# A change to a kernel

A Trainium2 kernel in raw Bass. Each change is traced through the code before it is run; then its result is given, and at the end why.

## The inputs

The reference program's inputs, by name, type and shape:

~~~text
x: float32 [16, 512, 256]
adj: float32 [512, 512]
L0_gnn_Wq: float32 [256, 256]
L0_gnn_Wk: float32 [256, 256]
L0_gnn_Wv: float32 [256, 256]
L1_gnn_weight: float32 [256, 256]
L1_gnn_bias: float32 [256]
L2_gnn_w3_w: float32 [256, 512]
L2_gnn_w3_b: float32 [256]
L2_gnn_u3_w: float32 [256, 256]
L2_gnn_u3_b: float32 [256]
L2_gnn_w4_w: float32 [256, 512]
L2_gnn_w4_b: float32 [256]
L2_gnn_w5_w: float32 [256, 512]
L2_gnn_w5_b: float32 [256]
L2_gnn_u5_w: float32 [256, 256]
L2_gnn_u5_b: float32 [256]
L3_gnn_Wq: float32 [256, 256]
L3_gnn_bq: float32 [256]
L3_gnn_Wk: float32 [256, 256]
L3_gnn_bk: float32 [256]
L3_gnn_Wv: float32 [256, 256]
L3_gnn_bv: float32 [256]
L3_gnn_Wo: float32 [256, 256]
L3_gnn_bo: float32 [256]
~~~

## The kernel

This version passes the check below. Parts that the changes do not touch are left out, as marked.

~~~python
import numpy as np
from contextlib import ExitStack
import concourse.bass as bass
from concourse import mybir
F32 = mybir.dt.float32
F32R = mybir.dt.float32r
ALU = mybir.AluOpType
ACT = mybir.ActivationFunctionType
AX = mybir.AxisListType
P = 128
LANES = 2
STEPS = 3
HEADS = 8
EPS = 1e-5
NEG = 1.0e9
def gnn_stack(nc, x, adj, wq0, wk0, wv0, w1, b1, w3, bw3, u3, bu3, w4, bw4, w5, bw5, u5, bu5,
              wq, bq, wk, bk, wv, bv, wo, bo, out):
    B, N, D = x.shape
    NT = N // P
    DT = D // P
    ITERS = B // LANES
    HD = D // HEADS
    PAIRS = HEADS // 2
    HEADJOBS = LANES * HEADS
    QT = NT * HEADJOBS
    UNIT = 2 * DT * N
    LT = (NT - 1) * HEADJOBS
    RING = 3 * NT
    assert NT * D == DT * N and HD == 32 and N == 512 and D == 256
    xv = x.rearrange("(i l) (t p) d -> l i p t d", l=LANES, p=P)
    ov = out.rearrange("(i l) (t p) d -> l i p t d", l=LANES, p=P)
    with ExitStack() as ctx:
        def sb(name, shape, dt=F32):
            return ctx.enter_context(nc.sbuf_tensor(name, shape, dt))
        def sem(name):
            return ctx.enter_context(nc.semaphore(name))
        def sems(name, n=LANES):
            return [sem(f"{name}{k}") for k in range(n)]
# ... lines 39 to 42 left out
        W = {n: sb(f"W_{n}", [P, 2, DT, D], F32R) for n in wnames}
# ... lines 44 to 60 left out
        rstd = sb("rstd", [P, LANES, NT])
        rsd = sb("rsd", [P, LANES, NT])
        ssq = sb("ssq", [P, LANES, NT])
        rnorm = sb("rnorm", [P, LANES, NT])
        nmax = sb("nmax", [P, RING])
        esum = sb("esum", [P, RING])
        rsum = sb("rsum", [P, RING])
        fa = sb("fa", [P, RING * N])
        ra = sb("ra", [P, 11 * UNIT - N], F32R)
        pt_whole = sb("pt_whole", [P, N])
        def fview(word, a, b):
            return fa[:, word:word + a * b].rearrange("p (a b) -> p a b", a=a)
        def rview(unit, a, b, units=1):
            return ra[:, unit * UNIT:(unit + units) * UNIT].rearrange("p (s a b) -> p s a b", a=a, b=b)
        def f32(v):
            return v.bitcast(F32)
        H, L = 0, 1
        XNS = [rview(0, NT, D), rview(1, NT, D)]
        HTS = [rview(2, DT, N), rview(3, DT, N)]
        AB = [rview(4, DT, N), rview(5, DT, N)]
        UB = [rview(8, DT, N), rview(9, DT, N)]
        RELH = [ra[:, (2 + l) * UNIT:(3 + l) * UNIT].rearrange("p (a b) -> p a b", a=NT) for l in range(2)]
        RELL = [ra[:, (4 + l) * UNIT:(5 + l) * UNIT].rearrange("p (a b) -> p a b", a=NT) for l in range(2)]
        STK = rview(0, 2, N, units=2)
        SRC = [rview(2, 4, N, units=2), rview(4, 4, N, units=2)]
        VP = ra[:, 6 * UNIT:8 * UNIT].rearrange("p (a e c) -> p a e c", e=2, c=P)
        X3T = rview(8, DT, N)
        PT = ra[:, 9 * UNIT:].rearrange("p (s b) -> p s b", b=N)
        REL = [fview(0, NT, N), fview(NT * N, NT, N)]
        XS = [fview(0, NT, D), fview(NT * N, NT, D)]
        hT = [fview(0, DT, N), fview(DT * N, DT, N)]
        tr, tz, thv = [fview((2 + k) * DT * N, DT, N) for k in range(3)]
        SC = fview(0, RING, N)
        XIN = [fview(2 * NT * N + l * NT * D, NT, D) for l in range(LANES)]
        assert (HEADJOBS - 2) % 3 == 2
        ps = ctx.enter_context(nc.psum_tensor("ps", [P, 8, N], F32))
        def pair(b):
            return ps[:, b:b + 2, :]
        Y = (6, 4)
        QK = ((2, 3, 4, 5), (3, 2, 3, 2))
        QK_AFTER = {1: 0, 3: 1, 5: 2, 7: 3}
        def natural(b):
            return ps[:, b:b + 2, :].rearrange("p b (t d) -> p (b t) d", d=D)
        adj_in = sem("adj_loaded"); w0_in = sem("layer_0_weights_loaded"); w2_in = sem("layer_2_weights_loaded")
        w3_in = sem("other_weights_loaded"); c_dve = sem("dve_chain")
        VIA_PSUM = ["g0", "wv0", "w4", "wd", "w5", "u3", "u5"]
        WT_BANK = [4, 5, 6, 7, 0, 1, 2]
        DIRECT = ["w1", "wk", "wv", "wo", "wq"]
        s_act = sem("setup_act"); s_dve = sem("setup_dve"); s_pe = sem("setup_pe"); s_pool = sem("setup_pool")
        NW, ND = len(VIA_PSUM), len(DIRECT)
        adjT_ps, wt_ps, flag_ps, crow_ps = 0, NT, NT + NW, NT + NW + 1
        adjT_h, wt_h, lo_sum, wd_h = 0, NT, NT + NW, NT + NW + 1
        deg, adjT_l, w2_sum, wt_l = 0, 1, 1 + NT, 1 + NT + 4
        lo_flag, flag, bv_r, biases = [wt_l + NW + k for k in range(4)]
        consts, deg_r, wq_s, wd_l, mask_r, vp_zero = 0, 5, 6, 7, 7 + ND, 8 + ND
        x_in = sems("x_loaded"); out_done = sems("out_stored")
        xT_ps = sems("xT_ps"); xT_h = sems("xT_h"); xT_l = sems("xT_l")
        xs_h = sems("x_split_h"); xs_l = sems("x_split")
        y_ps = sems("y_ps"); y_h = sems("y_h"); y_l = sems("y_l")
        s_ps = sems("gram_ps"); rel_f = sems("rel_masked"); rel_h = sems("rel_h"); rel_l = sems("rel_l")
        sq_f = sems("rel_squared"); sq_s = sems("squares_summed"); ssq_ps = sems("ssq_ps")
        ssq_c = sems("ssq_copied"); rn_r = sems("rnorm_ready")
        u_ps = sems("u_ps"); u_h = sems("u_h"); u_l = sems("u_l"); o_ps = sems("o_ps")
        ln_v = sems("ln_var"); ln_r = sems("ln_rstd")
        x1s_f = sems("x1_scaled"); x1_r = sems("x1_ready"); x1s_h = sems("x1s_h"); x1s_l = sems("x1s_l"); xb_r = sems("x1_plus_bias")
        t_ps = sems("t_ps"); t_h = sems("t_h"); t_l = sems("t_l"); o1_ps = sems("o1_ps")
        x2_r = sems("x2_ready")
        hT_ps = sems("hT_ps"); hT_h = sems("hT_h")
        h_f = sems("h_ready"); hT_l = sems("hT_l")
        xn_h = sems("hn_h"); xn_l = sems("hn_l")
        tp_ps = sems("hn_ps")
        a_ps = sem("a_ps"); a_h = sem("a_h"); a_l = sem("a_l")
        r_ps = sem("r_ps"); r_t = sem("r_tanh"); z_ps = sem("z_ps"); z_t = sem("z_tanh")
        v_ps = sem("hv_ps"); v_t = sem("hv_tanh"); rh_l = sem("rh_l")
        x3_r = sems("x3_ready"); x3_ps = sems("x3T_ps"); x3_h = sems("x3T_h"); x3_l = sems("x3T_l")
        qk_ps = sems("qk_ps"); qk_h = sems("qk_h"); qk_l = sems("qk_l")
        vv_ps = sems("v_ps"); vv_h = sems("v_h"); vv_l = sems("v_l")
        stk = sems("stacked", 4)
        sc_ps = sem("score_ps"); ttr = sem("score_masked"); ex = sem("score_exp"); nrm = sem("prob_ready")
        rs_r = sem("row_sum_inverted")
        pt_ps = sem("probT_ps"); pt_h = sem("probT_h"); pt_l = sem("probT_l"); pv = sem("pv_done")
        ot_l = sem("ot_l")
        yo_ps = sems("attn_out_ps"); yo_r = sems("attn_out_read"); xc_r = sems("x3_plus_const")
        x4_r = sems("x4_ready")
        CHAIN = 48 + 8
        W3_LOADS = 4 + 8 + 7 + 2
        gates = {"dve": sem("dve_gate"), "pool": sem("pool_gate"), "sp": sem("sp_gate")}
        def settle(eng, who):
            eng.sem_inc(gates[who], 1)
# ... lines 150 to 158 left out
        def _(sp):
            def rows(ap):
                return ap.rearrange("(t p) d -> p t d", p=P)
# ... lines 162 to 182 left out
            with sp.Fori(0, ITERS) as it:
                for n in range(HEADJOBS):
                    l, h, slot = n // HEADS, n % HEADS, n % 4
                    if h % 4 == 0:
                        sp.wait_ge(qk_l[l], it * 4 + (h // 4 * 2 + 2))
                        settle(sp, "sp")
                    if n >= 4:
# ... lines 190 to 204 left out
        def _(gp):
# ... lines 206 to 214 left out
            def load_x(l, i, k):
                settle(gp, "pool")
                gp.dma_start(XIN[l], xv[l][i]).then_inc(x_in[l], 16)
            def split_x(l, k):
                gp.wait_ge(x_in[l], 16 * k + 16)
                settle(gp, "pool")
                nc.gpsimd.tensor_scalar(XNS[l][:, H], XIN[l], 1.0, 1.0, ALU.mult, ALU.mult).then_inc(xs_h[l], 1)
                gp.wait_ge(xs_h[l], k + 1)
                nc.gpsimd.tensor_tensor(XNS[l][:, L], XIN[l], f32(XNS[l][:, H]), ALU.subtract).then_inc(xs_l[l], 1)
# ... lines 224 to 230 left out
            for k, name in enumerate(DIRECT):
                gp.wait_ge(s_act, wd_h + k + 1)
                nc.gpsimd.tensor_tensor((Wo if name == "wo" else W[name])[:, L], direct[name],
                                        f32((Wo if name == "wo" else W[name])[:, H]), ALU.subtract).then_inc(s_pool, 1)
            gp.wait_ge(s_pool, wd_l + ND)
            gp.wait_ge(s_pe, crow_ps + 1)
# ... lines 237 to 239 left out
            with gp.Fori(0, ITERS) as it:
                def rstd_of(l, k):
                    gp.wait_ge(ln_v[l], it * 4 + (k + 1))
                    nc.gpsimd.tensor_tensor(rstd[:, l, :], veps[:, l, :], mhalf[:, 0:NT],
                                            ALU.pow).then_inc(ln_r[l], 1)
                def squares(l):
                    gp.wait_ge(sq_f[l], it + 1)
                    for t in range(1, NT):
                        nc.gpsimd.tensor_tensor(REL[l][:, 0], REL[l][:, 0], REL[l][:, t],
                                                ALU.add).then_inc(sq_s[l], 1)
                        if t < NT - 1:
                            gp.wait_ge(sq_s[l], it * (NT - 1) + t)
                def rnorm_of(l):
                    gp.wait_ge(ssq_c[l], it + 1)
                    nc.gpsimd.tensor_tensor(rnorm[:, l, :], ssq[:, l, :], mhalf[:, 0:NT],
                                            ALU.pow).then_inc(rn_r[l], 1)
                def add_row(l, row, signal):
                    for t in range(NT):
                        ins = nc.gpsimd.tensor_tensor(xn[:, l, t], xn[:, l, t], row[:, :], ALU.add)
                    ins.then_inc(signal[l], 1)
# ... lines 260 to 271 left out
                rstd_of(0, 2)
                for n in range(HEADJOBS):
                    for c in range(0, NT, 2):
                        gp.wait_ge(ex, it * QT + (n * NT + c + 2))
# ... lines 276 to 287 left out
                    if 2 <= n < 2 + NT:
                        if n == 2:
                            gp.wait_ge(x3_ps[0], it + 1)
                        nc.gpsimd.tensor_tensor(xn[:, 0, n - 2], xn[:, 0, n - 2], crow[:, :],
                                                ALU.add).then_inc(xc_r[0], 1)
                    if HEADS <= n < HEADS + NT:
                        if n == HEADS:
                            gp.wait_ge(x3_ps[1], it + 1)
                        nc.gpsimd.tensor_tensor(xn[:, 1, n - HEADS], xn[:, 1, n - HEADS], crow[:, :],
                                                ALU.add).then_inc(xc_r[1], 1)
# ... lines 298 to 305 left out
        def _(act):
            def copy(dst, src):
                return nc.scalar.copy(dst, src)
            def xT_hi(l, k):
                act.wait_ge(xT_ps[l], k + 1)
                copy(HTS[l][:, H], pair(4 * l)).then_inc(xT_h[l], 1)
            def y_hi(l, k):
                act.wait_ge(y_ps[l], k + 1)
                copy(AB[l][:, H], pair(Y[l])).then_inc(y_h[l], 1)
            for t in range(NT):
                act.wait_ge(s_pe, adjT_ps + t + 1)
# ... lines 317 to 325 left out
            for name in DIRECT:
                if name == "wq":
                    act.wait_ge(s_pool, wq_s + 1)
                copy((Wo if name == "wo" else W[name])[:, H], direct[name]).then_inc(s_act, 1)
            for l in range(LANES):
                y_hi(l, 0)
# ... lines 332 to 334 left out
            with act.Fori(0, ITERS) as it:
                v = it + 1
                def hi(dst, src, ready, signal, value=None):
                    act.wait_ge(ready, v if value is None else value)
                    copy(dst, src).then_inc(signal, 1)
                def hi_tiles(dst, b, ready, signal):
                    for o in range(DT):
                        hi(dst[:, H, o], ps[:, b + o], ready, signal, it * DT + (o + 1))
                def enter(l, b):
                    hi(HTS[l][:, H], pair(b), hT_ps[l], hT_h[l])
                    act.wait_ge(hT_l[l], it * 3 + 1)
                    copy(hT[l], pair(b)).then_inc(h_f[l], 1)
                def rel_hi(l):
                    for c in range(2):
                        t = slice(2 * c, 2 * c + 2)
                        hi(RELH[l][:, t], REL[l][:, t], rel_f[l], rel_h[l], it * 2 + (c + 1))
                def x1s_hi(l):
                    for c in range(2):
                        t = slice(2 * c, 2 * c + 2)
                        hi(XNS[l][:, H, t], XS[l][:, t], x1s_f[l], x1s_h[l], it * 2 + (c + 1))
                def square(l):
                    act.wait_ge(rel_l[l], v)
                    nc.scalar.activation(REL[l][:, :, :], REL[l][:, :, :], ACT.Square).then_inc(sq_f[l], 1)
# ... lines 358 to 366 left out
                hi_tiles(AB[1], 4, t_ps[1], t_h[1])
                hi(XNS[0][:, H], xn[:, 0], x2_r[0], xn_h[0])
                enter(0, 2)
                for j in range(STEPS):
                    for l in range(LANES):
                        m = it * 6 + (j * 2 + l + 1)
                        o = 1 - l
                        hi(AB[0][:, H], pair(0), a_ps, a_h, m)
                        if j + l > 0 and not (l == 1 and j == STEPS - 1):
                            hi(HTS[o][:, H], hT[o], h_f[o], hT_h[o], it * 4 + (j + 1 + l))
                        if j + l > 0 and not (l == 1 and j == STEPS - 1):
                            hi(XNS[o][:, H], natural(6), tp_ps[o], xn_h[o], it * 3 + (j + l))
                        act.wait_ge(r_ps, m)
                        for d in range(DT):
                            ins = nc.scalar.activation(tr[:, d], ps[:, 2 + d], ACT.Tanh,
                                                       bias=cols[:, BR, d:d + 1], scale=0.5)
                        ins.then_inc(r_t, 1)
                        if l == 0 and j == 0:
                            hi(XNS[1][:, H], xn[:, 1], x2_r[1], xn_h[1])
                            enter(1, 6)
                        act.wait_ge(z_ps, m)
                        for d in range(DT):
                            ins = nc.scalar.activation(tz[:, d], ps[:, 2 + d], ACT.Tanh,
                                                       bias=cols[:, BZ, d:d + 1], scale=0.5)
                        ins.then_inc(z_t, 1)
                        if l == 1 and j == STEPS - 1:
                            hi(X3T[:, H], pair(0), x3_ps[0], x3_h[0])
                        act.wait_ge(v_ps, m)
                        for d in range(DT):
                            ins = nc.scalar.activation(thv[:, d], ps[:, 4 + d], ACT.Tanh,
                                                       bias=cols[:, BH, d:d + 1])
                        ins.then_inc(v_t, 1)
                def qk_hi(l, i):
                    d, k = i // 2, i % 2
                    act.wait_ge(qk_ps[l], it * 4 + (i + 1))
                    nc.scalar.activation(SRC[l][:, d, 2 * k], ps[:, QK[l][i]], ACT.Identity,
                                         bias=cols[:, (BQ, BK)[k], d:d + 1]).then_inc(qk_h[l], 1)
                def v_hi(l, b):
                    act.wait_ge(s_pool, vp_zero + 1)
                    act.wait_ge(vv_ps[l], v)
                    src = natural(b).rearrange("p t (j e c) -> p (t j) e c", e=2, c=HD)
                    copy(VP[:, :, 0, 0:HD], src[:, :, 0])
                    copy(VP[:, :, 1, 2 * HD:3 * HD], src[:, :, 1]).then_inc(vv_h[l], 1)
                for i in range(4):
                    qk_hi(0, i)
                for n in range(-2, HEADJOBS + 1):
                    def prob_hi(q):
                        if 0 <= n < HEADJOBS:
                            if n > 0:
                                act.wait_ge(pv, it * QT + ((n - 1) * NT + q + 1))
                            hi(PT[:, 2 * q + H] if q < NT - 1 else pt_whole[:, :], ps[:, 4 + q], pt_ps, pt_h, it * QT + (n * NT + q + 1))
                    def exponentials(q):
                        if n + 2 < HEADJOBS:
                            g = ((n + 2) * NT + q) % RING
                            act.wait_ge(ttr, it * QT + ((n + 2) * NT + q + 1 + 2))
                            nc.scalar.activation(SC[:, g], SC[:, g], ACT.Exp, bias=nmax[:, g:g + 1], scale=-1.0,
                                                 accum_out=esum[:, g:g + 1]).then_inc(ex, 1)
                    prob_hi(0)
                    prob_hi(1)
                    exponentials(0)
                    if n - 1 in QK_AFTER:
                        qk_hi(1, QK_AFTER[n - 1])
                    prob_hi(2)
                    exponentials(1)
                    if n == -2:
                        v_hi(0, 2)
                    if n == 0:
                        hi(X3T[:, H], pair(2), x3_ps[1], x3_h[1])
                    prob_hi(3)
                    exponentials(2)
                    exponentials(3)
                    if n == HEADS:
                        v_hi(1, 0)
                for l in range(LANES):
                    xT_hi(l, it + 1)
                for l in range(LANES):
                    y_hi(l, it + 1)
        @block.vector
        def _(dve):
            TT, STT, TS = nc.vector.tensor_tensor, nc.vector.scalar_tensor_tensor, nc.vector.tensor_scalar
            steps = [0]
            def prep(ins):
                steps[0] += 1
                ins.then_inc(c_dve, 1)
            def settled():
                dve.wait_ge(c_dve, steps[0])
            def xT_lo(l, k):
                dve.wait_ge(xT_h[l], k + 1)
                TT(HTS[l][:, L], pair(4 * l), f32(HTS[l][:, H]), ALU.subtract).then_inc(xT_l[l], 1)
            def y_lo(l, k):
                dve.wait_ge(y_h[l], k + 1)
                TT(AB[l][:, L], pair(Y[l]), f32(AB[l][:, H]), ALU.subtract).then_inc(y_l[l], 1)
            dve.wait_ge(adj_in, 16)
            prep(nc.vector.reduce_sum(dtmp[:, 0, :], adj_n[:, :, :], AX.X))
            settled()
            TS(dtmp[:, 1, :], dtmp[:, 0, :], 1.2e-38, None, ALU.max).then_inc(s_dve, 1)
            for t in range(NT):
                dve.wait_ge(s_act, adjT_h + t + 1)
                TT(adjT[:, L, t], ps[:, t, :], f32(adjT[:, H, t]), ALU.subtract).then_inc(s_dve, 1)
            dve.wait_ge(w2_in, 16 * 5)
            prep(TT(st4[:, :, 0:D], st4[:, :, 0:D], st4[:, :, D:2 * D], ALU.add))
            prep(TT(st3[:, :, 0:D], st3[:, :, 0:D], st3[:, :, D:2 * D], ALU.add))
            settled()
            dve.sem_inc(s_dve, 1)
            TT(st3[:, :, 0:D], st3[:, :, 0:D], st4[:, :, 0:D], ALU.subtract).then_inc(s_dve, 1)
            TT(st5[:, :, 0:D], st5[:, :, 0:D], st5[:, :, D:2 * D], ALU.add).then_inc(s_dve, 1)
            TS(stu5, stu5, 0.5, None, ALU.mult).then_inc(s_dve, 1)
# ... lines 474 to 506 left out
            with dve.Fori(0, ITERS) as it:
                v = it + 1
                done = [0]
                def link(ins):
                    done[0] += 1
                    ins.then_inc(c_dve, 1)
                    dve.wait_ge(c_dve, it * CHAIN + (steps[0] + done[0]))
                def lo(dst, src, hi, wait_sem, value, signal):
                    dve.wait_ge(wait_sem, value)
                    TT(dst, src, f32(hi), ALU.subtract).then_inc(signal, 1)
                def lo_tile(dst, b, o, ready, signal):
                    lo(dst[:, L, o], ps[:, b + o], dst[:, H, o], ready, it * DT + (o + 1), signal)
                def statistics(l):
                    for t in range(NT):
                        ins = nc.vector.bn_stats(stats[:, l, t, :], xn[:, l, t, :])
                    link(ins)
                    settle(dve, "dve")
                    for t in range(NT):
                        ins = nc.vector.bn_aggr(mv[:, l, t, :], stats[:, l, t, :])
                    link(ins)
                    TS(veps[:, l, :], mv[:, l, :, 1], EPS, None, ALU.add).then_inc(ln_v[l], 1)
                def normalize(l, k, signal):
                    dve.wait_ge(ln_r[l], it * 4 + (k + 1))
                    if k == 0:
                        link(TT(rsd[:, l, :], rstd[:, l, :], dinv[:, :], ALU.mult))
                        for t in range(NT):
                            ins = TS(XS[l][:, t], xn[:, l, t], mv[:, l, t, 0:1], rsd[:, l, t:t + 1],
                                     ALU.subtract, ALU.mult)
                            if t % 2:
                                ins.then_inc(x1s_f[l], 1)
                        for c in range(2):
                            t = slice(2 * c, 2 * c + 2)
                            lo(XNS[l][:, L, t], XS[l][:, t], XNS[l][:, H, t], x1s_h[l], it * 2 + (c + 1), x1s_l[l])
                    for t in range(NT):
                        ins = TS(xn[:, l, t], xn[:, l, t], mv[:, l, t, 0:1], rstd[:, l, t:t + 1],
                                 ALU.subtract, ALU.mult)
                    ins.then_inc(signal[l], 1)
                def residual(l, b, scale, x):
                    for t in range(NT):
                        ins = STT(xn[:, l, t], natural(b)[:, t], scale[:, t:t + 1], x[:, t],
                                  ALU.mult, ALU.add)
                    link(ins)
                def rel_of(l):
                    dve.wait_ge(s_ps[l], v)
                    for c in range(2):
                        t = slice(2 * c, 2 * c + 2)
                        TT(REL[l][:, t], pair(4 * l + 2 * c), adj_n[:, t], ALU.mult).then_inc(rel_f[l], 1)
                    for c in range(2):
                        t = slice(2 * c, 2 * c + 2)
                        dve.wait_ge(rel_h[l], it * 2 + (c + 1))
                        ins = TT(RELL[l][:, t], REL[l][:, t], f32(RELH[l][:, t]), ALU.subtract)
                    ins.then_inc(rel_l[l], 1)
                def norms(l):
                    dve.wait_ge(ssq_ps[l], v)
                    nc.vector.tensor_copy(ssq[:, l, :], ps[:, 4 * l, 0:NT]).then_inc(ssq_c[l], 1)
                def after_layer_0(l):
                    dve.wait_ge(rn_r[l], v)
                    dve.wait_ge(o_ps[l], v)
                    dve.wait_ge(out_done[l], it * 16 + 16)
                    dve.wait_ge(s_pool, wd_l + ND)
                    residual(l, 4 * l + 2, rnorm[:, l], XIN[l])
                    statistics(l)
                def after_layer_1(l):
                    dve.wait_ge(o1_ps[l], v)
                    dve.wait_ge(xb_r[l], v)
                    residual(l, 4 * l + 2, dinv, xn[:, l])
                    if l == 1:
                        enter_layer_2(0, 2)
                    statistics(l)
                def enter_layer_2(l, b):
                    dve.wait_ge(hT_h[l], it * 3 + 1)
                    TT(HTS[l][:, L], pair(b), f32(HTS[l][:, H]), ALU.subtract).then_inc(hT_l[l], 1)
                rel_of(0)
                rel_of(1)
                lo_tile(UB[0], 0, 0, u_h[0], u_l[0])
                lo_tile(UB[0], 0, 1, u_h[0], u_l[0])
                lo_tile(UB[1], 4, 0, u_h[1], u_l[1])
                norms(0)
                after_layer_0(0)
                lo_tile(UB[1], 4, 1, u_h[1], u_l[1])
                normalize(0, 0, x1_r)
                norms(1)
                after_layer_0(1)
                lo_tile(AB[0], 0, 0, t_h[0], t_l[0])
                lo_tile(AB[0], 0, 1, t_h[0], t_l[0])
                normalize(1, 0, x1_r)
                after_layer_1(0)
                lo_tile(AB[1], 4, 0, t_h[1], t_l[1])
                lo_tile(AB[1], 4, 1, t_h[1], t_l[1])
                normalize(0, 1, x2_r)
                lo(XNS[0][:, L], xn[:, 0], XNS[0][:, H], xn_h[0], it * 3 + 1, xn_l[0])
                after_layer_1(1)
                def after_layer_2(l, count):
                    dve.wait_ge(tp_ps[l], count)
                    link(TT(xn[:, l], natural(6), xn[:, l], ALU.add))
                    statistics(l)
                def qk_lo(l, i):
                    d, k = i // 2, i % 2
                    dve.wait_ge(qk_h[l], it * 4 + (i + 1))
                    STT(SRC[l][:, d, 2 * k + L], ps[:, QK[l][i]], cols[:, (BQ, BK)[k], d:d + 1],
                        f32(SRC[l][:, d, 2 * k]), ALU.add, ALU.subtract).then_inc(qk_l[l], 1)
                for j in range(STEPS):
                    for l in range(LANES):
                        m = it * 6 + (j * 2 + l + 1)
                        o = 1 - l
                        last = l == 1 and j == STEPS - 1
                        lo(AB[0][:, L], pair(0), AB[0][:, H], a_h, m, a_l)
                        if j + l == 0:
                            normalize(1, 1, x2_r)
                        if j + l > 0 and not last:
                            lo(HTS[o][:, L], hT[o], HTS[o][:, H], hT_h[o], it * 3 + (j + 1 + l), hT_l[o])
                            lo(XNS[o][:, L], natural(6), XNS[o][:, H], xn_h[o], it * 3 + (j + 1 + l), xn_l[o])
                        if last:
                            after_layer_2(0, it * 3 + 3)
                        dve.wait_ge(r_t, m)
                        if j == 0:
                            dve.wait_ge(h_f[l], it * 4 + 1)
                        link(STT(tr, tr, 1.0, hT[l], ALU.add, ALU.mult))
                        link(nc.vector.tensor_copy(AB[1][:, H], tr))
                        TT(AB[1][:, L], tr, f32(AB[1][:, H]), ALU.subtract).then_inc(rh_l, 1)
                        if l == 0 and j == 0:
                            lo(XNS[1][:, L], xn[:, 1], XNS[1][:, H], xn_h[1], it * 3 + 1, xn_l[1])
                            enter_layer_2(1, 6)
                        if last:
                            normalize(0, 2, x3_r)
                            lo(X3T[:, L], pair(0), X3T[:, H], x3_h[0], v, x3_l[0])
                        dve.wait_ge(v_t, m + 1)
                        link(TT(thv, thv, hT[l], ALU.subtract))
                        dve.wait_ge(z_t, m + 1)
                        link(STT(tz, tz, 1.0, thv, ALU.add, ALU.mult))
                        if last:
                            qk_lo(0, 0)
                            qk_lo(0, 1)
                        STT(hT[l], tz, 0.5, hT[l], ALU.mult, ALU.add).then_inc(h_f[l], 1)
                def v_lo(l, b):
                    dve.wait_ge(vv_h[l], v)
                    src = natural(b).rearrange("p t (j e c) -> p (t j) e c", e=2, c=HD)
                    TT(VP[:, :, 0, HD:2 * HD], src[:, :, 0], f32(VP[:, :, 0, 0:HD]), ALU.subtract)
                    TT(VP[:, :, 1, 3 * HD:4 * HD], src[:, :, 1], f32(VP[:, :, 1, 2 * HD:3 * HD]),
                       ALU.subtract).then_inc(vv_l[l], 1)
                def after_layer_3(l):
                    dve.wait_ge(yo_ps[l], v)
                    dve.wait_ge(xc_r[l], it * NT + NT)
                    TT(xn[:, l], natural(2), xn[:, l], ALU.add).then_inc(yo_r[l], 1)
                qk_lo(0, 2)
                qk_lo(0, 3)
                dve.wait_ge(s_pool, mask_r + 1)
                for n in range(-2, HEADJOBS + 1):
                    def masked(q):
                        if n + 2 < HEADJOBS:
                            g = ((n + 2) * NT + q) % RING
                            dve.wait_ge(sc_ps, it * QT + ((n + 2) * NT + q + 1))
                            if n >= 1 and q == 0:
                                dve.wait_ge(pt_ps, it * QT + n * NT)
                            settle(dve, "dve")
                            nc.vector.tensor_tensor_reduce(
                                out=SC[:, g], in0=ps[:, ((n + 2) * NT + q) % 2], in1=mask[:, q], scale=-1.0,
                                scalar=3.0e38, op0=ALU.add, op1=ALU.min, accum_out=nmax[:, g:g + 1]
                            ).then_inc(ttr, 1)
                    def prob_lo(q):
                        if 0 <= n < HEADJOBS:
                            lo(PT[:, 2 * q + L], ps[:, 4 + q], PT[:, 2 * q + H], pt_h, it * QT + (n * NT + q + 1), pt_l)
                    masked(0)
                    masked(1)
                    if n == -1:
                        v_lo(0, 2)
                        normalize(1, 2, x3_r)
                    if n == 0:
                        lo(X3T[:, L], pair(2), X3T[:, H], x3_h[1], v, x3_l[1])
                    prob_lo(0)
                    if n - 1 in QK_AFTER:
                        qk_lo(1, QK_AFTER[n - 1])
                    masked(2)
                    prob_lo(1)
                    masked(3)
                    prob_lo(2)
                    if n == -2:
                        after_layer_2(1, it * 3 + 3)
                    if n >= 2 and n % 2 == 0:
                        pr = n // 2 - 1
                        tile, k = (pr % PAIRS) // 2, 2 * (pr % 2)
                        dst, src = SRC[pr // PAIRS], ps[:, 2 + pr % 2]
                        dve.wait_ge(pv, it * QT + n * NT)
                        link(nc.vector.tensor_copy(dst[:, tile, k + H], src))
                        TT(dst[:, tile, k + L], src, f32(dst[:, tile, k + H]), ALU.subtract).then_inc(ot_l, 1)
                    if n == HEADS:
                        v_lo(1, 0)
                        after_layer_3(0)
                        dve.wait_ge(yo_r[0], v)
                        statistics(0)
                    if n == HEADS + 1:
                        normalize(0, 3, x4_r)
                for l in range(LANES):
                    xT_lo(l, it + 1)
                after_layer_3(1)
                dve.wait_ge(yo_r[1], v)
                statistics(1)
                y_lo(0, it + 1)
                normalize(1, 3, x4_r)
                y_lo(1, it + 1)
                assert done[0] == CHAIN, done
        @block.tensor
        def _(pe):
            mm = nc.tensor.matmul
            def mm3(dst, w_h, w_l, m_h, m_l, first, last):
                mm(dst, w_h, m_h, start=first, stop=False)
                mm(dst, w_l, m_h, start=False, stop=False)
                return mm(dst, w_h, m_l, start=False, stop=last)
            def through(b, w, src, first=True, last=True, again=False, lo_ready=None):
                for o in range(DT):
                    c = slice(o * P, (o + 1) * P)
                    for d in range(DT):
                        mm(ps[:, b + o, :], w[:, H, d, c], src[:, H, d], start=first and d == 0, stop=False,
                           skip_group_check=again)
                        mm(ps[:, b + o, :], w[:, L, d, c], src[:, H, d], start=False, stop=False,
# ... lines 722 to 724 left out
                for o in range(DT):
                    for d in range(DT):
                        ins = mm(ps[:, b + o, :], w[:, H, d, o * P:(o + 1) * P], src[:, L, d], start=False,
                                 stop=last and d == DT - 1, skip_group_check=again)
                return ins
            def gather(b, xs, mh, ml, o):
                c = slice(o * P, (o + 1) * P)
                for t in range(NT):
                    ins = mm3(ps[:, b + o, :], xs[:, H, t, c], xs[:, L, t, c], mh[:, t], ml[:, t],
                              t == 0, t == NT - 1)
                return ins
# ... lines 736 to 755 left out
                def hi_part(t):
                    for d in range(DT):
                        c = slice(t * P, (t + 1) * P)
                        mm(dst[:, t], src[:, H, d, c], w[:, H, d], start=d == 0, stop=False)
                        mm(dst[:, t], src[:, H, d, c], w[:, L, d], start=False, stop=False)
                def lo_part(t):
                    for d in range(DT):
                        ins = mm(dst[:, t], src[:, L, d, t * P:(t + 1) * P], w[:, H, d], start=False,
                                 stop=d == DT - 1)
                    return ins
# ... lines 766 to 775 left out
            def transpose_nodes(b, src):
                for d in range(DT):
                    for t in range(NT):
                        ins = nc.tensor.transpose(ps[:, b + d, t * P:(t + 1) * P], src[:, t, d * P:(d + 1) * P],
                                                  ident[:, :])
                return ins
            def transpose_features(b, src):
                dst = natural(b)
                for t in range(NT):
                    for d in range(DT):
                        ins = nc.tensor.transpose(dst[:, t, d * P:(d + 1) * P], src[:, d, t * P:(t + 1) * P],
                                                  ident[:, :])
                return ins
# ... lines 789 to 811 left out
            def x_transposed(l, k):
                pe.wait_ge(x_in[l], 16 * k + 16)
                transpose_nodes(4 * l, XIN[l]).then_inc(xT_ps[l], 1)
            def y_of(l, k):
                pe.wait_ge(xT_l[l], k + 1)
                through(Y[l], W["g0"], HTS[l]).then_inc(y_ps[l], 1)
# ... lines 818 to 831 left out
            with pe.Fori(0, ITERS) as it:
                v = it + 1
                def gram(l):
                    pe.wait_ge(y_l[l], v)
                    for t in range(NT):
                        c = slice(t * P, (t + 1) * P)
                        for d in range(DT):
                            ins = mm3(ps[:, 4 * l + t, :], HTS[l][:, H, d, c], HTS[l][:, L, d, c],
                                      AB[l][:, H, d], AB[l][:, L, d], d == 0, d == DT - 1)
                    ins.then_inc(s_ps[l], 1)
                def u_of(l, o):
                    if o == 0:
                        pe.wait_ge(rel_l[l], v)
                        pe.wait_ge(xs_l[l], v)
                    gather(4 * l, XNS[l], RELH[l], RELL[l], o).then_inc(u_ps[l], 1)
                def out_0(l):
                    pe.wait_ge(u_l[l], it * DT + DT)
                    pe.wait_ge(sq_s[l], it * (NT - 1) + (NT - 1))
                    for t in range(NT):
                        ins = mm(ps[:, 4 * l, t:t + 1], REL[l][:, 0, t * P:(t + 1) * P], ones1[:, :],
                                 start=True, stop=True)
                    ins.then_inc(ssq_ps[l], 1)
                    to_natural(4 * l + 2, UB[l], W["wv0"]).then_inc(o_ps[l], 1)
                def t_of(l):
                    pe.wait_ge(x1s_h[l], it * 2 + 2)
                    gather_adj(4 * l, XNS[l], (x1s_l[l], it * 2 + 2), t_ps[l])
                def out_1(l):
                    pe.wait_ge(s_pool, wd_l + ND)
                    pe.wait_ge(t_h[l], it * DT + DT)
                    to_natural(4 * l + 2, AB[l], W["w1"], (t_l[l], it * DT + DT)).then_inc(o1_ps[l], 1)
                def h_transposed(l, b):
                    pe.wait_ge(x2_r[l], v)
                    transpose_nodes(b, xn[:, l]).then_inc(hT_ps[l], 1)
# ... lines 865 to 876 left out
                h_transposed(0, 2)
                def x3_transposed(l, b):
                    pe.wait_ge(x3_r[l], v)
                    transpose_nodes(b, xn[:, l]).then_inc(x3_ps[l], 1)
                for j in range(STEPS):
                    for l in range(LANES):
# ... lines 883 to 897 left out
                        through(2, W["w4"], AB[0], first=False, lo_ready=(a_l, m)).then_inc(r_ps, 1)
                        pe.wait_ge(v_t, m)
                        through(4, W["w5"], AB[0], last=False)
                        if l == 0 and j == 0:
                            h_transposed(1, 6)
                        pe.wait_ge(r_t, m)
                        through(2, W["wd"], AB[0], first=False, again=True).then_inc(z_ps, 1)
                        if l == 1 and j == STEPS - 1:
                            x3_transposed(0, 0)
                        pe.wait_ge(rh_l, m)
                        through(4, W["u5"], AB[1], first=False).then_inc(v_ps, 1)
                def qk_of(l, i):
                    w = W[("wq", "wk")[i % 2]]
                    c = slice(i // 2 * P, (i // 2 + 1) * P)
                    dst = ps[:, QK[l][i], :]
                    for d in range(DT):
                        mm(dst, w[:, H, d, c], X3T[:, H, d], start=d == 0, stop=False)
                        mm(dst, w[:, L, d, c], X3T[:, H, d], start=False, stop=False)
                    pe.wait_ge(x3_l[l], v)
                    for d in range(DT):
                        ins = mm(dst, w[:, H, d, c], X3T[:, L, d], start=False, stop=d == DT - 1)
                    ins.then_inc(qk_ps[l], 1)
                pe.wait_ge(x3_h[0], v)
                pe.wait_ge(z_t, it * 6 + 7)
                qk_of(0, 0)
                qk_of(0, 1)
                pe.wait_ge(v_t, it * 6 + 7)
                qk_of(0, 2)
                qk_of(0, 3)
                pe.wait_ge(qk_l[0], it * 4 + 2)
                to_natural(2, X3T, W["wv"]).then_inc(vv_ps[0], 1)
                pe.wait_ge(h_f[1], it * 4 + 4)
                transpose_features(6, hT[1]).then_inc(tp_ps[1], 1)
                for n in range(-2, HEADJOBS + 1):
                    if 0 <= n < HEADJOBS:
                        pe.wait_ge(nrm, it * QT + (n + 1) * NT)
                    s = n - 1
                    pr = s // 2
                    if n >= 1:
                        if n == 1:
                            pe.wait_ge(x3_l[1], v)
                        if s in (2, 4, 6):
                            pe.wait_ge(qk_l[1], it * 4 + s // 2)
                        if s % 2 == 0 and pr % PAIRS >= 2:
                            pe.wait_ge(ot_l, it * (HEADJOBS // 2) + (pr - 1))
                        if s == HEADS:
                            pe.wait_ge(yo_r[0], v)
                            pe.wait_ge(vv_l[1], v)
                    if n == HEADS + 1:
                        pe.wait_ge(vv_l[1], v)
                    for k in range(NT):
                        if n >= 1 and k < NT - 1:
                            pe.wait_ge(pt_l, it * LT + (s * (NT - 1) + k + 1))
                        elif n >= 1:
                            pe.wait_ge(pt_h, it * QT + (s + 1) * NT)
                        if n == 0 and k == 0:
                            pe.wait_ge(qk_l[0], it * 4 + 4)
                        if n == 0 and k == 2:
                            pe.wait_ge(ln_v[1], it * 4 + 3)
                        if 0 <= n < HEADJOBS:
                            for q in range(NT):
                                ins = nc.tensor.transpose(ps[:, 4 + k, q * P:(q + 1) * P],
                                                          SC[:, (n * NT + q) % RING, k * P:(k + 1) * P],
                                                          ident[:, :])
                            ins.then_inc(pt_ps, 1)
                        if n >= 1:
                            w = VP[:, k * PAIRS + pr % PAIRS, s % 2, :]
                            dst = ps[:, 2 + pr % 2, :]
                            if k < NT - 1:
                                mm(dst, w, PT[:, 2 * k + H], start=s % 2 == 0 and k == 0, stop=False)
                                mm(dst, w, PT[:, 2 * k + L], start=False, stop=False).then_inc(pv, 1)
                            else:
                                mm(dst, f32(w), pt_whole[:, :], start=False, stop=s % 2 == 1).then_inc(pv, 1)
                        if n == 0 and k == 2:
                            pe.wait_ge(vv_l[0], v)
                            x3_transposed(1, 2)
                        if n + 2 < HEADJOBS:
                            g = (n + 2) * NT + k
                            if k == 0:
                                slot = (n + 2) % 4
                                pe.wait_ge(stk[slot], it * (64 * HEADJOBS // 4) + 64 * ((n + 2) // 4 + 1))
                            pe.wait_ge(ttr, it * QT + (g + 1))
                            mm(ps[:, g % 2, :], STK[:, slot, 0, k * P:(k + 1) * P], STK[:, slot, 1, :],
                               start=True, stop=True).then_inc(sc_ps, 1)
                    if n in QK_AFTER:
                        i = QK_AFTER[n]
                        if i > 0:
                            pe.wait_ge(ot_l, it * (HEADJOBS // 2) + i)
                        qk_of(1, i)
                    if n == HEADS:
                        pe.wait_ge(ttr, it * QT + ((n + 3) * NT + 2))
                        to_natural(0, X3T, W["wv"]).then_inc(vv_ps[1], 1)
                    if n == HEADJOBS:
                        pe.wait_ge(ttr, it * QT + (QT + 2))
                        for l in range(LANES):
                            x_transposed(l, it + 1)
                    if n == HEADS or n == HEADJOBS:
                        l = n // HEADS - 1
                        pe.wait_ge(ot_l, it * (HEADJOBS // 2) + n // 2)
                        if l == 0:
                            pe.wait_ge(qk_l[1], it * 4 + 4)
                        dst = natural(2)
                        for t in range(NT):
                            c = slice(t * P, (t + 1) * P)
                            for pr in range(PAIRS):
                                k = 2 * (pr % 2)
                                ins = mm3(dst[:, t], SRC[l][:, pr // 2, k + H, c], SRC[l][:, pr // 2, k + L, c],
                                          Wo[:, H, pr], Wo[:, L, pr], pr == 0, pr == PAIRS - 1)
                        ins.then_inc(yo_ps[l], 1)
                for l in range(LANES):
                    y_of(l, it + 1)
_INS = ["x", "adj", "L0_gnn_Wq", "L0_gnn_Wk", "L0_gnn_Wv", "L1_gnn_weight", "L1_gnn_bias",
        "L2_gnn_w3_w", "L2_gnn_w3_b", "L2_gnn_u3_w", "L2_gnn_u3_b", "L2_gnn_w4_w", "L2_gnn_w4_b",
        "L2_gnn_w5_w", "L2_gnn_w5_b", "L2_gnn_u5_w", "L2_gnn_u5_b",
        "L3_gnn_Wq", "L3_gnn_bq", "L3_gnn_Wk", "L3_gnn_bk", "L3_gnn_Wv", "L3_gnn_bv", "L3_gnn_Wo", "L3_gnn_bo"]
def kernel(**inputs):
    import concourse.bacc as bacc
    from concourse.bass_utils import run_bass_kernel_spmd
    nc = bacc.Bacc("TRN2", target_bir_lowering=False, num_devices=1)
    arrays, args = {}, []
    for name in _INS:
        a = np.ascontiguousarray(inputs[name])
        arrays[f"in_{name}"] = a
        args.append(nc.dram_tensor(f"in_{name}", a.shape, mybir.dt.from_np(a.dtype), kind="ExternalInput").ap())
    shape = tuple(inputs["x"].shape)
    args.append(nc.dram_tensor("out_0", shape, F32, kind="ExternalOutput").ap())
    gnn_stack(nc, *args)
# ... lines 1025 to 1027 left out
~~~

## The check

Each version is built for the chip and then run in the instruction-level simulator with its race detector on. The run must end, and the outputs must be finite and agree with the reference within bounds. A version can fail by a data race, a semaphore race, a deadlock, NaN or inf, wrong values, a read of memory that it has not written, or a refusal by the build. The simulator fills memory that was never written with NaN and refuses most reads of bytes that still belong to an earlier tile.

## Change 1, to the kernel above

~~~diff
--- before.py
+++ after.py
@@ -97,8 +97,8 @@
         def pair(b):
             return ps[:, b:b + 2, :]
         Y = (6, 4)
-        QK = ((2, 3, 4, 5), (3, 2, 3, 2))
-        QK_AFTER = {1: 0, 3: 1, 5: 2, 7: 3}
+        QK = ((2, 3, 4, 5), (3, 3, 2, 3))
+        QK_AFTER = {0: 0, 1: 1, 3: 2, 5: 3}
         def natural(b):
             return ps[:, b:b + 2, :].rearrange("p b (t d) -> p (b t) d", d=D)
         adj_in = sem("adj_loaded"); w0_in = sem("layer_0_weights_loaded"); w2_in = sem("layer_2_weights_loaded")
@@ -431,7 +431,7 @@
                     if n == -2:
                         v_hi(0, 2)
                     if n == 0:
-                        hi(X3T[:, H], pair(2), x3_ps[1], x3_h[1])
+                        hi(X3T[:, H], pair(6), x3_ps[1], x3_h[1])
                     prob_hi(3)
                     exponentials(2)
                     exponentials(3)
@@ -570,8 +570,6 @@
                     dve.wait_ge(o1_ps[l], v)
                     dve.wait_ge(xb_r[l], v)
                     residual(l, 4 * l + 2, dinv, xn[:, l])
-                    if l == 1:
-                        enter_layer_2(0, 2)
                     statistics(l)
                 def enter_layer_2(l, b):
                     dve.wait_ge(hT_h[l], it * 3 + 1)
@@ -595,6 +593,7 @@
                 lo_tile(AB[1], 4, 1, t_h[1], t_l[1])
                 normalize(0, 1, x2_r)
                 lo(XNS[0][:, L], xn[:, 0], XNS[0][:, H], xn_h[0], it * 3 + 1, xn_l[0])
+                enter_layer_2(0, 2)
                 after_layer_1(1)
                 def after_layer_2(l, count):
                     dve.wait_ge(tp_ps[l], count)
@@ -672,7 +671,7 @@
                         v_lo(0, 2)
                         normalize(1, 2, x3_r)
                     if n == 0:
-                        lo(X3T[:, L], pair(2), X3T[:, H], x3_h[1], v, x3_l[1])
+                        lo(X3T[:, L], pair(6), X3T[:, H], x3_h[1], v, x3_l[1])
                     prob_lo(0)
                     if n - 1 in QK_AFTER:
                         qk_lo(1, QK_AFTER[n - 1])
@@ -934,10 +933,8 @@
                     s = n - 1
                     pr = s // 2
                     if n >= 1:
-                        if n == 1:
-                            pe.wait_ge(x3_l[1], v)
                         if s in (2, 4, 6):
-                            pe.wait_ge(qk_l[1], it * 4 + s // 2)
+                            pe.wait_ge(qk_l[1], it * 4 + (s // 2 + 1))
                         if s % 2 == 0 and pr % PAIRS >= 2:
                             pe.wait_ge(ot_l, it * (HEADJOBS // 2) + (pr - 1))
                         if s == HEADS:
@@ -953,7 +950,8 @@
                         if n == 0 and k == 0:
                             pe.wait_ge(qk_l[0], it * 4 + 4)
                         if n == 0 and k == 2:
-                            pe.wait_ge(ln_v[1], it * 4 + 3)
+                            x3_transposed(1, 6)
+                            pe.wait_ge(x3_l[1], v)
                         if 0 <= n < HEADJOBS:
                             for q in range(NT):
                                 ins = nc.tensor.transpose(ps[:, 4 + k, q * P:(q + 1) * P],
@@ -968,9 +966,6 @@
                                 mm(dst, w, PT[:, 2 * k + L], start=False, stop=False).then_inc(pv, 1)
                             else:
                                 mm(dst, f32(w), pt_whole[:, :], start=False, stop=s % 2 == 1).then_inc(pv, 1)
-                        if n == 0 and k == 2:
-                            pe.wait_ge(vv_l[0], v)
-                            x3_transposed(1, 2)
                         if n + 2 < HEADJOBS:
                             g = (n + 2) * NT + k
                             if k == 0:
@@ -981,8 +976,12 @@
                                start=True, stop=True).then_inc(sc_ps, 1)
                     if n in QK_AFTER:
                         i = QK_AFTER[n]
-                        if i > 0:
-                            pe.wait_ge(ot_l, it * (HEADJOBS // 2) + i)
+                        if i == 0:
+                            pe.wait_ge(vv_l[0], v)
+                        elif i == 1:
+                            pe.wait_ge(qk_l[1], it * 4 + 1)
+                        else:
+                            pe.wait_ge(ot_l, it * (HEADJOBS // 2) + (i - 1))
                         qk_of(1, i)
                     if n == HEADS:
                         pe.wait_ge(ttr, it * QT + ((n + 3) * NT + 2))
~~~

### Trace

1. The hunks, in order.
 - `QK[1]` goes from (3,2,3,2) to (3,3,2,3) and `QK_AFTER` to {0:0, 1:1, 3:2, 5:3}. This sets PSUM banks 2 and 3 and the job at which each lane 1 Q/K tile is made.
 - ScalarE's `hi(X3T[:, H], ...)` at n == 0 reads `pair(6)` instead of `pair(2)`. Its place is unchanged.
 - VectorE's `enter_layer_2(0, 2)` moves from inside `after_layer_1(1)` to just before it.
 - VectorE's `lo(X3T[:, L], ...)` at n == 0 reads `pair(6)`.
 - TensorE loses the n == 1 wait on `x3_l[1]`, and the `qk_l[1]` wait for s in (2,4,6) becomes s // 2 + 1.
 - At n == 0, k == 2, TensorE's wait on `ln_v[1]` is replaced by `x3_transposed(1, 6)` and `pe.wait_ge(x3_l[1], v)`, ahead of the k == 2 transposes. The old `vv_l[0]` wait and `x3_transposed(1, 2)` after them are removed.
 - Before `qk_of(1, i)`: i = 0 waits on `vv_l[0]`, i = 1 waits on `qk_l[1]` 1, and later ones wait on `ot_l` i - 1.

2. Banks of the new Q/K tiles. i = 0 goes to bank 3 after n = 0 and i = 1 to bank 3 after n = 1. Is i = 1 ordered behind the readers of i = 0? `pe.wait_ge(qk_l[1], it * 4 + 1)` waits for `qk_lo(1, 0)`, which itself waited on `qk_h[1]`, so both readers are done. For pr = 0 (s = 0, 1) the head output uses bank 2, so i = 1 after n = 1 in bank 3 is free of it. i = 2 (after n = 3) uses bank 2. By then s = 2 has begun pr = 1 in bank 3, and `ot_l` >= 1 covers the copy of pr = 0 out of bank 2. i = 3 (after n = 5) uses bank 3. s = 4 is pr = 2 in bank 2, and `ot_l` >= 2 covers pr = 1 out of bank 3. The bank plan holds.

3. The s-waits. s = 2 (n = 3) writes bank 3 and needs i = 0 and 1 drained: value 2. s = 4 writes bank 2 and needs i = 2 drained: value 3. s = 6 writes bank 3 and needs i = 3: value 4. All three match s // 2 + 1.
 The consumers run at n - 1 in `QK_AFTER`, that is n = 1, 2, 4, 6. For s = 2 at n = 3, `qk_lo(1, 1)` sits in VectorE's n = 2 pass, behind nothing that needs TensorE's n = 3 work. These waits can be met.

4. The `enter_layer_2` move. It waits on `hT_h[0]`, which ScalarE gives in `enter(0, 2)` after `hT_ps[0]`. TensorE's `h_transposed(0, 2)` needs `x2_r[0]`, signalled by `normalize(0, 1, x2_r)`, which is still ahead on VectorE. Lines 865 to 876 are left out, so TensorE's exact neighbours there cannot be read. `out_1` as printed needs `t_h` and `t_l`, and both lane 1 `lo_tile` calls on AB[1] precede the move. No printed wait closes a cycle here.
 Could the earlier `hT_l[0]` release a write over data still live? ScalarE then copies into `hT[0]`, words 0 to 1023 of `fa`. That range was XS[0], whose last VectorE reads are in `normalize(0, 0)`. The residual of lane 1 reads banks 6 and 7, and `h_transposed(1, 6)` waits for `x2_r[1]`, which comes later. The printed lines show no new overlap; lines 883 to 897 are unseen.

5. Banks 6 and 7 for the lane 1 x3 transpose. The earlier content is `transpose_features(6, hT[1])`, read by `after_layer_2(1, ...)` at VectorE n == -2. `x3_transposed` waits on `x3_r[1]`, signalled by `normalize(1, 2, x3_r)` at n == -1, after that read and its `link`. This also covers the removed `ln_v[1]` wait. The destination is PSUM and the readers are ScalarE and VectorE, which may read it.
 X3T is still the operand of lane 0's `to_natural(2, X3T, W["wv"])`. That is earlier on TensorE, whose matmuls complete in program order, so `x3_ps[1]` implies those reads ended.

6. Now TensorE's n == 0 pass, it = 0, v = 1, with counts.
 - k = 0: transposes into bank 4, `pt_ps` = 1. Then the score for g = 8, `sc_ps` = 9.
 - k = 1: transposes into bank 5, `pt_ps` = 2. Then the score for g = 9, `sc_ps` = 10.
 - k = 2: `x3_transposed(1, 6)` raises `x3_ps[1]` to 1, then `pe.wait_ge(x3_l[1], v)` waits for 1. Only after it come the transposes whose `ins.then_inc(pt_ps, 1)` gives 3.
 Who raises `x3_l[1]`? Only VectorE's `lo(X3T[:, L], pair(6), X3T[:, H], x3_h[1], v, x3_l[1])`, which waits for `x3_h[1]` >= 1.

7. Who raises `x3_h[1]`, and can ScalarE get there? Its n == 0 pass is in this order: `prob_hi(0)`, `prob_hi(1)`, `exponentials(0)`, `prob_hi(2)`, `exponentials(1)`, then `if n == 0: hi(X3T[:, H], pair(6), x3_ps[1], x3_h[1])`.
 - `prob_hi(0)` needs `pt_ps` 1 and `prob_hi(1)` needs 2: both met.
 - `exponentials(0)` needs `ttr` 0 + 8 + 0 + 3 = 11. TensorE's own wait `ttr >= g + 1` with g = 0 implies a start offset of 2, so 11 is masked(0) of this pass. VectorE issues it before its X3T line, on `sc_ps` 9: met.
 - `prob_hi(2)` waits for `pt_ps` >= 0 * 4 + 2 + 1 = 3. The value is 2.
 The X3T copy lies behind that wait on ScalarE's own stream.

8. Is there another way to reach 3? The only printed increment of `pt_ps` is one per k on TensorE, at the k-th set of transposes, and TensorE has stopped before the k = 2 set. A seed of `pt_ps` in the left-out lines would contradict `prob_hi(0)` waiting for exactly 1 after the first set. In the old order the k = 2 transposes came first and raised `pt_ps` to 3, and the x3 transpose followed.
 The cycle is therefore complete: TensorE waits on `x3_l[1]`, VectorE on `x3_h[1]`, ScalarE on `pt_ps` 3, and that increment is behind TensorE's wait. It does not depend on timing.

9. Remaining place: `qk_of(1, 0)` after n = 0 waits on `vv_l[0]`, which `v_lo(0, 2)` gives at VectorE n == -1. That would be sound but is not reached.

10. Weighing: the bank moves, the Q/K counts and the `enter_layer_2` move all trace clean in the printed lines. The three-engine cycle in the first iteration at n = 0, k = 2 is certain on every schedule, and nothing earlier in the run shows a fault. The forecast is a deadlock.

Verdict before the run: it deadlocks (chance of passing: 2 in 100).

### Result

The version deadlocked.

~~~text
DeadlockException: Deadlock detected!
simulate(): machine quiescent with 17 timeline(s) still parked — deadlock:
  Core 0: PE waits for DVE, DVE waits for ACT, ACT waits for PE.
  The program has branches, so an instruction said to be still to come may never run.
  Core 0: PE is stuck at I-3724 (Matmult, kernel.py:957): x3T_l1 (Sem210) is 0 and must be >= 1. DVE I-1998 (TensorTensor, kernel.py:516) would add 1, but DVE is stuck at it.
  Core 0: DVE is stuck at I-1998 (TensorTensor, kernel.py:516): x3T_h1 (Sem208) is 
~~~

## Trying a fix

Steps 6 to 8 found this deadlock. PE's parked instruction and its need for `x3T_l1` >= 1 are step 6's wait; DVE's I-1998, named as its supplier, is step 7's `lo`, stuck on `x3T_h1`, where the message is cut. Banks 6 and 7 need both readers before the k == 2 transposes, so ScalarE's copy must precede `prob_hi(2)`.

~~~diff
--- before.py
+++ after.py
@@ -427,10 +427,10 @@
                     if n - 1 in QK_AFTER:
                         qk_hi(1, QK_AFTER[n - 1])
+                    if n == 0:
+                        hi(X3T[:, H], pair(6), x3_ps[1], x3_h[1])
                     prob_hi(2)
                     exponentials(1)
                     if n == -2:
                         v_hi(0, 2)
-                    if n == 0:
-                        hi(X3T[:, H], pair(6), x3_ps[1], x3_h[1])
                     prob_hi(3)
                     exponentials(2)
~~~

At n = 0 the copy now needs only `prob_hi(1)`, with `pt_ps` 2, and `exponentials(0)`, with `ttr` 11. Both arrive before TensorE's stop, as does `sc_ps` 10 for VectorE. `x3_l[1]` then orders both readers before banks 6 and 7 are overwritten. No count changes, and the Q/K bank waits recount cleanly. The remaining risk is a second fault in the earlier `enter_layer_2(0, 2)` or in left-out lines, which the deadlock could have hidden; it looks small. Chance of passing: 88 in 100.

The patched version passed the check.

The pass confirms that the ring is gone and that the bank moves hold in the simulator; it was not run on a chip. The patch cures the fault and keeps the whole change, but at n == 0 `prob_hi(2)` and `exponentials(1)` now queue behind the copy. The forecast's "needs only" is false: the copy also waits for `x3_ps[1]`, raised before the stop. Its "Both arrive before TensorE's stop" is too strong for `ttr` 11: VectorE raises that on `sc_ps` 9, and TensorE does not wait for it before the stop; it only needs nothing from behind the stop. The `lo` that the cause calls "step 7's" is quoted in step 6.

## Why change 1 failed

The deciding rule comes from the code: each engine stream meets its waits in written order, so a wait must not stand ahead of a signal that its supplier needs first. Before the change the k == 2 transposes came first, and TensorE did not wait for `x3_l[1]` until n == 1. A chip would hang too (not run): the Trainium skill's page on debugging hangs names an unsatisfiable set of semaphore waits as a cause.

The trace in hindsight. The forecast was right, and by the real cause. Steps 6 and 7 decided it. One inference in step 7 does not hold: it says the wait with g = 0 "implies a start offset of 2", but `ttr >= 1` there implies only at least 1. The 2 fits the `+ 1 + 2` in `exponentials`, and the needed 11 is right. Step 8's dismissal of a seeded `pt_ps` was an inference about left-out lines, drawn from the printed wait in `prob_hi(0)`. The result bears it out, since ACT waits for PE while `x3T_l1` is 0. The patched version's pass supports the clean findings of steps 2 to 5 and the wait in step 9 in the simulator, including the `enter_layer_2` move beside unseen lines, though no run tested those hunks alone.

To carry over. When a wait for another engine's result is moved ahead of a signalling instruction on the same queue, walk each engine in the chain in written order and check that none must first pass a wait on that later signal.
